# A change to a kernel

A Trainium2 kernel in Tile. Each change is traced through the code before it is run; then its result is given, and at the end why.

## The inputs

From the reference program:

~~~python
kernel_name = 'mk_seq_preln_d4_jaxref_r8_2dfd1f'
~~~

The reference program's inputs, by name, type and shape:

~~~text
L0_attn_x: float32 [4, 1024, 128]
L0_attn_Wq: float32 [128, 128]
L0_attn_Wk: float32 [128, 128]
L0_attn_Wv: float32 [128, 128]
L0_attn_Wb: float32 [128, 8]
L0_attn_ln_w: float32 [128]
L0_attn_ln_b: float32 [128]
L0_ffn_W1: float32 [128, 512]
L0_ffn_b1: float32 [512]
L0_ffn_quantum_phases: float32 [512]
L0_ffn_quantum_weights_real: float32 [512]
L0_ffn_quantum_weights_imag: float32 [512]
L0_ffn_W2: float32 [512, 128]
L0_ffn_b2: float32 [128]
L1_attn_W_Q: float32 [128, 128]
L1_attn_W_KV: float32 [128, 256]
L1_attn_W1: float32 [128, 128]
L1_attn_b1: float32 [128]
L1_attn_W2: float32 [128, 128]
L1_attn_b2: float32 [128]
L1_ffn_gate_w: float32 [128, 8]
L1_ffn_gate_b: float32 [8]
L1_ffn_expert_w: float32 [8, 128, 128]
L1_ffn_expert_b: float32 [8, 128]
L2_attn_Wq: float32 [128, 128]
L2_attn_bq: float32 [128]
L2_attn_Wk: float32 [128, 128]
L2_attn_bk: float32 [128]
L2_attn_Wv: float32 [128, 1024]
L2_attn_bv: float32 [1024]
L2_attn_gamma: float32 [128]
L2_attn_beta: float32 [128]
L2_ffn_W_r: float32 [128, 128]
L2_ffn_W_k: float32 [128, 128]
L2_ffn_W_v: float32 [128, 128]
L2_ffn_mu_r: float32 [128]
L2_ffn_mu_k: float32 [128]
L3_attn_q_w: float32 [128, 128]
L3_attn_k_w: float32 [128, 128]
L3_attn_v_w: float32 [128, 128]
L3_attn_out_w: float32 [128, 128]
L3_attn_out_b: float32 [128]
L3_ffn_w_gate: float32 [8, 128]
L3_ffn_w1: float32 [8, 128, 64]
L3_ffn_w2: float32 [8, 64, 128]
L3_ffn_w3: float32 [8, 128, 64]
L3_ffn_sw1: float32 [128, 128]
L3_ffn_sw2: float32 [128, 128]
L3_ffn_sw3: float32 [128, 128]
L3_ffn_expert_bias: float32 [8]
~~~

## The kernel

This version passes the check below. Parts that the changes do not touch are left out, as marked.

~~~python
import math
from contextlib import ExitStack
import concourse.bass as bass
import concourse.tile as tile
from concourse import mybir
from concourse._compat import with_exitstack
from concourse.masks import make_identity
F32 = mybir.dt.float32
AF = mybir.ActivationFunctionType
ALU = mybir.AluOpType
AX = mybir.AxisListType
PSUM = bass.MemoryType.PSUM
P = 128
NB, SEQ, D = 4, 1024, 128
TPB = SEQ // P
NT = NB * TPB
# ... lines 17 to 20 left out
class Net:
    def __init__(self, ctx, tc, w, out):
# ... lines 23 to 25 left out
        self.const = ctx.enter_context(tc.tile_pool(name="const", bufs=1))
        self.x = self.const.tile([P, NT, D], F32, tag="x", name="x")
        self.xnT = self.const.tile([P, NB * SEQ], F32, tag="xnT", name="xnT")
        self.ident = self.const.tile([P, P], F32, tag="ident", name="ident")
        make_identity(nc, self.ident)
        self.ones = self.const.tile([P, P], F32, tag="ones", name="ones")
        nc.vector.memset(self.ones, 1.0)
        self.eps = self.const.tile([P, 1], F32, tag="eps", name="eps")
        nc.vector.memset(self.eps, EPS)
        self.st0 = self.const.tile([P, NB, TPB, 6], F32, tag="st0", name="st0")
        self.sums = self.const.tile([P, 2, NB, TPB], F32, tag="sums", name="sums")
# ... lines 37 to 41 left out
    def load(self, tag, src, shape):
        t = self.const.tile(shape, F32, tag=tag, name=tag)
        self.nc.sync.dma_start(t, src)
        return t
# ... lines 46 to 57 left out
    def tok(self, t, n=P):
        return self.xnT[:, t * P : t * P + n]
# ... lines 60 to 72 left out
    def layernorm(self, twice=None):
        tc = self.tc
        with tc.tile_pool(name="ln", bufs=2) as pool, tc.tile_pool(name="ln_ps", bufs=4, space=PSUM) as ps:
# ... lines 76 to 79 left out
    def ln_batch(self, pool, ps, b, twice=None):
# ... lines 81 to 141 left out
    def ln_scale(self, pool, ps, b, by, twice=None):
# ... lines 143 to 145 left out
        for n in range(TPB // 4):
            tp = ps.tile([P, 4, P], F32, tag="tp", name="tp")
# ... lines 148 to 155 left out
    def add_bias(self, t, bias):
        xs = self.x[:, t : t + 4, :]
        self.nc.gpsimd.tensor_add(xs, xs, bias.unsqueeze(1).to_broadcast([P, 4, D]))
    def add_four(self, t, ps):
        xs = self.x[:, t : t + 4, :]
# ... lines 161 to 170 left out
    def l0_attn(self):
        nc, tc = self.nc, self.tc
        wkvb, wq, ln_w, ln_b = self.l0
        H, HD, C = 8, 16, 32
        NS, LAG = SEQ // C, 15
        PARTS = (1, 4, 8, 12, 16, 20, 24, 28, 31)
        mm = nc.tensor.matmul
        tok = self.xnT.rearrange("p (c r) -> p c r", r=P)
        with ExitStack() as c_:
# ... lines 180 to 196 left out
            vk = one.tile([P, NS, H, 2 * HD], F32, tag="vk", name="vk")
            beta = one.tile([P, NS, H], F32, tag="beta", name="beta")
            rn = one.tile([P, NS, H], F32, tag="rn", name="rn")
# ... lines 200 to 205 left out
            nc.vector.tensor_copy(pick, self.ident.rearrange("p (j v) -> p j v", j=4)[:, :, 0:HD])
            for S in Ss:
                nc.vector.tensor_scalar_mul(
                    S.rearrange("p g b (j v) -> p (g b) j v", j=4),
                    self.ident.rearrange("p (j v) -> p j v", j=4)[:, :, HD:].unsqueeze(1).to_broadcast([P, 2 * NB, 4, HD]),
# ... lines 211 to 224 left out
            above = one.tile([P, C, C], F32, tag="above", name="above")
# ... lines 226 to 232 left out
            def spread(a):
                return a.unsqueeze(2).to_broadcast([P, H, HD])
            with tc.tile_pool(name="dnl", bufs=NB) as ln, tc.tile_pool(name="dnp", bufs=3, space=PSUM) as pp_, tc.tile_pool(
                name="dnx", bufs=2, space=PSUM
            ) as ps:
                st = [self.stats(ln, self.x[:, b * TPB : (b + 1) * TPB, :], TPB) for b in range(NB)]
                for i in range(TPB):
                    c4 = slice(4 * i, 4 * i + 4)
                    tp = ps.tile([P, NB, P], F32, tag="tp", name="tp")
                    for b in range(NB):
                        xn = ln.tile([P, D], F32, tag="xn", name="xn")
                        self.norm(ln, xn, self.x[:, b * TPB + i, :], *st[b], i)
                        nc.tensor.transpose(tp[:, b, :], xn, self.ident)
                    nc.scalar.copy(
                        tok[:, c4].rearrange("p c (b t) -> p b c t", b=NB), tp.rearrange("p b (c t) -> p b c t", c=4)
                    )
                    for c in (4 * i, 4 * i + 2):
                        c2 = slice(c, c + 2)
                        pp = pp_.tile([P, 2, 512], F32, tag="pp", name="pp")
                        for j in range(2):
                            mm(pp[:, j, 0:264], lhsT=tok[:, c + j], rhs=wkvb, start=True, stop=True)
                        sg = two.tile([P, 2, 136], F32, tag="sg", name="sg")
                        nc.scalar.activation(sg, pp[:, :, 128:264], AF.Sigmoid)
                        v = two.tile([P, 256], F32, tag="pr", name="v", bufs=4).rearrange("p (c d) -> p c d", c=2)
                        nc.vector.tensor_mul(v, pp[:, :, 128:256], sg[:, :, 0:128])
                        nc.scalar.copy(vk[:, c2, :, 0:HD], pp[:, :, 0:128].rearrange("p c (h d) -> p c h d", h=H))
                        nc.vector.tensor_copy(beta[:, c2, :], sg[:, :, 128:136])
                        sh = [P, 2, H, HD]
                        nc.gpsimd.tensor_mul(
                            vk[:, c2, :, HD:], v.rearrange("p c (h d) -> p c h d", h=H),
                            sg[:, :, 128:136].unsqueeze(3).to_broadcast(sh),
                        )
                        sq = two.tile([P, 256], F32, tag="pr", name="sq", bufs=4).rearrange("p (c h d) -> p c h d", c=2, h=H)
# ... lines 266 to 273 stand in the diff
            psm = c_.enter_context(tc.tile_pool(name="dnm", bufs=2, space=PSUM))
            c_.enter_context(tc.manual_schedule())
            sp = psp.tile([P, 2, NB, 64], F32, tag="sp", name="sp")
            z = ups[0].rearrange("p a b -> p (a b)")
# ... lines 278 to 286 stand in the diff
                for g in range(2):
                    for j in range(4):
                        hr = slice(32 * j, 32 * j + 32)
                        mm(sc[:, j, g * P : g * P + P], lhsT=w[hr, g, :], rhs=r[hr, g, :], start=True, stop=True)
                return sc.rearrange("p j (g t) -> p j g t", g=2)
            def flip(c):
                kn = kns[c % len(kns)]
                nc.gpsimd.tensor_mul(kn[:, :, 0:HD], vk[:, c, :, 0:HD], spread(rn[:, c, :]))
                nc.gpsimd.tensor_mul(vk[:, c, :, 0:HD], kn[:, :, 0:HD], spread(beta[:, c, :]))
                tp = ptp.tile([P, 2, 2, P], F32, tag="tp", name="tp")
                for i, t in enumerate((kn, vk[:, c])):
                    for g in range(2):
                        nc.tensor.transpose(
                            tp[:, i, g, :], t[:, 4 * g : 4 * g + 4, :].rearrange("p a b -> p (a b)"), self.ident
                        )
                yield
                kt = two.tile([P, 2, P], F32, tag="kt", name="kt", bufs=LAG + 1)
                nc.scalar.copy(kt, tp[:, 0])
                bt = two.tile([P, 2, P], F32, tag="bt", name="bt", bufs=3)
                nc.scalar.copy(bt, tp[:, 1])
                kT[c] = (kt, bt)
            def gram(c):
                kt, bt = kT[c]
                sc = score(kt, bt, 0)
                yield
                kk = two.tile([P, H, P], F32, tag="kk", name="kk")
                nc.scalar.copy(kk.rearrange("p (j g) t -> p j g t", g=2), sc)
                for b in range(NB):
                    r = slice(C * b, C * b + C)
# ... lines 316 to 319 left out
            def solve(n, part):
# ... lines 321 to 324 left out
                for j in range(PARTS[part], PARTS[part + 1]):
                    yield
                    sh = [P, j, C - 1 - j]
                    pr = two.tile([P, 256], F32, tag="pr", name="pr", bufs=4)
                    pv = pr[:, 0 : sh[1] * sh[2]].rearrange("p (a b) -> p a b", a=sh[1])
                    nc.vector.tensor_mul(
                        pv, T[:, 0:j, j : j + 1].to_broadcast(sh), L[:, j : j + 1, j + 1 :].to_broadcast(sh)
                    )
                    yield
# ... lines 334 to 338 left out
            def by_turns(runs):
                while runs:
                    runs = [r for r in runs if next(r, self) is not self]
                    yield
            def fetch(c):
                tb = tbs[c % len(tbs)]
                for b in range(NB):
                    r = slice(C * b, C * b + C)
                    nc.sync.dma_start(tb[r, :, r], td[c, b].rearrange("h s t -> s h t"))
            def query(n, g):
                if g == 0:
                    qs[n] = two.tile([P, 4, 2, P], F32, tag="qp", name="qp")
                pq = ptp.tile([P, 2, 2, P], F32, tag="tp", name="pq").rearrange("p a b c -> p (a b c)")
                mm(
                    pq, lhsT=wqp[:, 4 * g : 4 * g + 4, :].rearrange("p a b -> p (a b)"),
                    rhs=tok[:, 4 * n : 4 * n + 4], start=True, stop=True,
                )
                nc.scalar.copy(qs[n][:, :, g, :], pq.rearrange("p (c t) -> p c t", c=4))
# ... lines 357 to 380 left out
            def of(n):
                return self.x.rearrange("p (b t) d -> p t b d", b=NB)[:, n]
            def reload(n):
                o = two.tile([P, NB, D], F32, tag="on", name="on", bufs=3)
# ... lines 385 to 398 left out
            def norm(n):
                o, mv, rs = outs.pop(n)
                nc.vector.reciprocal(rs, rs)
                for b in range(NB):
                    nc.vector.scalar_tensor_tensor(o[:, b, :], o[:, b, :], mv[:, b, 0:1], ln_w, ALU.subtract, ALU.mult)
                    xs = of(n)[:, b, :]
# ... lines 405 to 413 left out
            for slot in range(-LAG - 1, NS + 4):
                c = slot
                n, part = divmod(slot + 10, 4)
                cut = by_turns([solve(n - i, part + 4 * i) for i in (1, 0) if 0 <= n - i < NS // 4])
                run = 0 <= c < NS
                ahead = []
                if 0 <= c + 2 < NS:
                    fetch(c + 2)
                for _ in cut:
# ... lines 423 to 428 left out
                if 0 <= c + LAG + 1 < NS:
                    ahead.append(flip(c + LAG + 1))
                if 0 <= c + LAG < NS:
                    ahead.append(gram(c + LAG))
                for step in ahead:
                    next(step)
# ... lines 435 to 438 left out
                for step in ahead[0:1]:
                    next(step, None)
# ... lines 441 to 443 left out
                for step in ahead[1:]:
                    next(step, None)
                if slot - 2 in reloads:
                    root(reloads.index(slot - 2))
                if run:
# ... lines 449 to 454 left out
                    if c + 1 < NS:
                        for j in range(4):
                            r, d = slice(32 * j, 32 * j + HD), slice(HD * j, HD * j + HD)
                            nc.scalar.copy(Ss[(c + 1) % 2][r, :, :, d], sp[r, :, :, d])
                new = apply(c + 1) if 0 <= c + 1 < NS else None
                if run:
# ... lines 461 to 468 left out
                    nc.scalar.copy(ot, oT)
                if new is not None:
                    wus[c + 1] = wu = two.tile([P, 2, P], F32, tag="wu", name="wu")
                    nc.scalar.copy(wu, new)
                if 0 <= c + 2 < NS:
# ... lines 474 to 477 left out
                if run:
# ... lines 479 to 482 left out
                        mm(
                            op[:, g, :], lhsT=ot[:, g, :], rhs=pick.rearrange("p j v -> p (j v)"),
                            start=False, stop=True, skip_group_check=True,
                        )
# ... lines 487 to 492 stand in the diff
                    moments(reloads.index(slot - 1))
                if slot - 2 in reloads:
                    norm(reloads.index(slot - 2))
                if slot - 3 in reloads:
                    next_moments(reloads.index(slot - 3))
    def l0_ffn_load(self):
        W2 = self.w["L0_ffn_W2"]
        self.f0 = dict(
            W1=self.mat("L0_ffn_W1"),
            W2=self.load("L0_ffn_W2", W2.rearrange("(c p) d -> p c d", p=P), [P, 4, D]),
# ... lines 503 to 506 left out
    def turns(self, pool, r, shape):
        nc = self.nc
        n = pool.tile(shape, F32, tag="rnd", name="rnd")
        nc.vector.tensor_scalar(n, r, MAGIC, MAGIC, ALU.add, ALU.subtract)
        nc.vector.tensor_sub(r, r, n)
    def l0_ffn(self, behind):
# ... lines 513 to 516 left out
        with ExitStack() as c_:
# ... lines 518 to 522 left out
            ph = c_.enter_context(tc.tile_pool(name="f0h", bufs=3, space=PSUM))
# ... lines 524 to 528 left out
            def angles():
                nc.vector.tensor_scalar_mul(ang[:, 1, :], f["th"], INV)
                nc.vector.tensor_scalar(ang[:, 2, :], f["th"], INV, 0.25, ALU.mult, ALU.add)
                nc.vector.scalar_tensor_tensor(ang[:, 0, :], f["b1"], 0.1, f["th"], ALU.mult, ALU.add)
# ... lines 533 to 539 left out
            def chunk(n):
                act = two.tile([P, NF, 512], F32, tag="act", name="act")
                for c in range(NF):
                    hp = ph.tile([P, 512], F32, tag="hp", name="hp")
                    nc.tensor.matmul(
                        hp, lhsT=f["W1"][:, c * P : (c + 1) * P], rhs=self.tok(4 * n, 512), start=True, stop=True
# ... lines 546 to 551 left out
                    nc.vector.scalar_tensor_tensor(s, s, co[:, c : c + 1], hp, ALU.mult, ALU.add)
# ... lines 553 to 563 left out
            self.ln_combine(few, self.st0, self.sums[:, 0], self.sums[:, 1])
# ... lines 565 to 593 left out
    def l1_attn(self):
# ... lines 595 to 627 left out
        with tc.tile_pool(name="l1o", bufs=2) as two, tc.tile_pool(name="l1q", bufs=2, space=PSUM) as ps:
            tp = ps.tile([P, D], F32, tag="one", name="tp", bufs=1)
# ... lines 630 to 632 left out
            wp = ps.tile([P, D], F32, tag="one", name="wp", bufs=1)
# ... lines 634 to 636 left out
            b2p = ps.tile([1, D], F32, tag="two", name="b2p", bufs=1)
# ... lines 638 to 640 left out
            bp = ps.tile([P, D], F32, tag="two", name="bp", bufs=1)
# ... lines 642 to 665 left out
    def l1_rounds(self, keep, kT, vT, mask):
# ... lines 667 to 672 left out
        NC = SEQ // CH
        mm = nc.tensor.matmul
        bad = keep.tile([1, 1], mybir.dt.int32, tag="bad", name="bad")
        with ExitStack() as c_:
            one = c_.enter_context(tc.tile_pool(name="rdc", bufs=1))
            two = c_.enter_context(tc.tile_pool(name="rd", bufs=2))
            php = c_.enter_context(tc.tile_pool(name="rdh", bufs=2, space=PSUM))
            pyp = c_.enter_context(tc.tile_pool(name="rdy", bufs=1, space=PSUM))
            ptr = c_.enter_context(tc.tile_pool(name="rdt", bufs=2, space=PSUM))
# ... lines 682 to 694 left out
            class Chunk:
                ident = self.ident
# ... lines 697 to 702 left out
                    self.all = two.tile([P, ITERS + 2, 2, P], F32, tag="all", name="all", bufs=3)
# ... lines 704 to 709 left out
                def k_rows(self):
                    tp = sq(php, "hp")
# ... lines 712 to 868 left out
            tp = ptr.tile([1, NC * 6], F32, tag="tr", name="cp")
# ... lines 870 to 884 left out
    def l1_steps(self, kT, vT):
# ... lines 886 to 889 left out
        with tc.tile_pool(name="stc", bufs=1) as one, tc.tile_pool(name="st", bufs=2) as two, tc.tile_pool(
# ... lines 891 to 902 left out
    def l1_step(self, ps, sb, k, v):
# ... lines 904 to 909 left out
        def step(w, u):
# ... lines 911 to 924 left out
        rp = ps.tile([NB, 4, P], F32, tag="rp", name="rp")
# ... lines 926 to 954 left out
        nc, E = self.nc, 8
# ... lines 956 to 965 left out
        nc.vector.tensor_reduce(r, g, axis=AX.X, op=ALU.max)
        nc.vector.tensor_sub(g, g, rb)
        nc.scalar.activation(g, g, AF.Exp)
        nc.vector.tensor_reduce(r, g, axis=AX.X, op=ALU.add)
# ... lines 970 to 972 left out
    def l1_ffn(self):
        nc, tc = self.nc, self.tc
        gw, gb, ew = self.f1
        E, OWN = 8, 5
        with ExitStack() as c:
# ... lines 978 to 985 left out
            ps = c.enter_context(tc.tile_pool(name="f1p", bufs=2, space=PSUM))
# ... lines 987 to 1011 left out
            def tile_of(t, g):
                xs = self.x[:, t, :]
                eps = []
                for h in range(2):
                    ep = ps.tile([P, 4, D], F32, tag="ep", name="ep", bufs=3)
                    nc.tensor.matmul(
                        ep.rearrange("p a b -> p (a b)"), lhsT=self.tok(t),
                        rhs=ew[:, 4 * h : 4 * h + 4, :].rearrange("p a b -> p (a b)"), start=True, stop=True,
                    )
                    eps.append(ep)
                sc = two.tile([P, E - OWN, D], F32, tag="sc", name="sc")
                for e in range(OWN, E):
                    nc.scalar.mul(sc[:, e - OWN, :], eps[e // 4][:, e % 4, :], g[:, e : e + 1])
                for e in range(OWN):
                    nc.vector.scalar_tensor_tensor(xs, eps[e // 4][:, e % 4, :], g[:, e : e + 1], xs, ALU.mult, ALU.add)
                for e in range(OWN, E):
                    nc.gpsimd.tensor_add(xs, xs, sc[:, e - OWN, :])
# ... lines 1029 to 1045 left out
    def attentions(self):
# ... lines 1047 to 1049 left out
        TURNS = 2 * TPB
        LAG = 11
# ... lines 1052 to 1060 left out
        with ExitStack() as c:
# ... lines 1062 to 1067 left out
            nc.vector.tensor_reduce(wvs, a2["wv"].rearrange("p (d j) -> p d j", j=8), axis=AX.X, op=ALU.add)
            row = one.tile([1, P], F32, tag="row", name="row")
            nc.vector.tensor_reduce(row, a2["bv"].rearrange("p (d j) -> p d j", j=8), axis=AX.X, op=ALU.add)
            vp = sm.tile([P, P], F32, tag="sm", name="vp")
            nc.tensor.matmul(vp, lhsT=self.ones[0:1, :], rhs=row, start=True, stop=True)
# ... lines 1073 to 1077 left out
            M = NB * (two_.G + three.G)
            ends = M * TURNS + LAG + 1
            md = dram.tile([M, 2, 4, 4, P], F32, tag="md", name="md")
            ones = one.tile([1, 4, 32], F32, tag="ones1", name="ones1")
            nc.gpsimd.memset(ones, 0.0)
            nc.gpsimd.memset(ones[:, :, ONE : ONE + 1], 1.0)
            cp = sm.tile([P, 1], F32, tag="sm", name="cp")
            nc.tensor.matmul(
                cp, lhsT=ones.rearrange("p a b -> p (a b)"), rhs=self.ones[0:1, 0:1], start=True, stop=True
            )
            col = one.tile([P, 1], F32, tag="onec", name="onec")
            nc.vector.tensor_copy(col, cp)
            w1 = self.f0["W1"]
# ... lines 1091 to 1096 stand in the diff
            nc.vector.tensor_scalar_mul(wh, wvf, 0.5)
            kring = [one.tile([P, SEQ], F32, tag=f"k{i}", name=f"k{i}") for i in range(3)]
            qring = [one.tile([P, SEQ], F32, tag=f"q{i}", name=f"q{i}") for i in range(3)]
            zero = one.tile([8, 256], F32, tag="zero", name="zero")
            vring = [one.tile([P, TPB * 16, 32], F32, tag=f"v{i}", name=f"v{i}") for i in range(2)]
# ... lines 1102 to 1104 left out
            def ready(i):
                nc.gpsimd.memset(qring[i], 0.0)
                nc.scalar.copy(kring[i], col.to_broadcast([P, SEQ]))
# ... lines 1108 to 1116 left out
            state = [dict(q=qring[m % 3], k=kring[m % 3]) for m in range(M)]
            batch = [dict() for _ in range(2 * NB)]
            for m, st in enumerate(state):
# ... lines 1120 to 1125 left out
            def pair(name):
                return [pap.tile([P, 512], F32, tag="pa", name=name) for _ in range(2)]
# ... lines 1128 to 1134 left out
            def turned(name, src):
                ps = pair(name)
                for i in range(TPB):
                    nc.tensor.transpose(ps[i // 4][:, i % 4 * P : i % 4 * P + P], src(i), self.ident)
                return ps
            def value(n):
                ba = batch[n]
                L, b = ba["L"], ba["b"]
                pv = products("pv", lambda i: self.tok(b * TPB + i), L.wv)
# ... lines 1144 to 1146 left out
                nc.scalar.copy(v[0], pv[0])
# ... lines 1148 to 1150 left out
                row = vrow.rearrange("p (h d) -> p h d", h=L.H).unsqueeze(1).to_broadcast([P, 4, L.H, L.HD])
                v4, p4 = ([t.rearrange("p (i h) d -> p i h d", h=L.H) for t in ts] for ts in (v, pv))
                nc.gpsimd.tensor_add(v4[0], v4[0], row)
                if n < 2:
                    nc.scalar.copy(v[1], pv[1])
# ... lines 1156 to 1158 left out
            def project(n, name):
# ... lines 1160 to 1164 left out
                for i in range(2):
                    nc.tensor.matmul(pp[i], lhsT=w_, rhs=self.tok(b * TPB + 4 * i, 512), start=True, stop=True)
                lo, hi = halves(t)
                if col_ is None:
                    nc.scalar.copy(lo, pp[0])
# ... lines 1170 to 1308 left out
            def at(turn, rnd, what, *args):
                jobs.setdefault((turn, rnd), []).append((what, args))
# ... lines 1311 to 1319 left out
            def heads(n):
                ba = batch[n]
                b, H, HD = ba["b"], 8, 16
                xs = self.x[:, b * TPB : (b + 1) * TPB, :]
                o, sums = ba["o"], ba["s"][0:H]
                rec = two.tile([P, TPB, 16], F32, tag="rec", name="rec")[:, :, 0:H]
                def weights():
                    tp = [t.rearrange("p (r h) -> p r h", r=4) for t in pair("tp")]
# ... lines 1328 to 1332 left out
                def turn():
                    ov = o.rearrange("p (s r) -> p r s", r=8)
                    tp = turned("tp2", lambda r: ov[:, r, :])
# ... lines 1336 to 1344 left out
            def mixed_heads(n):
                ba = batch[n]
                b, H, HD = ba["b"], 16, 8
                o, sums, corr = ba["o"], ba["s"], ba["corr"]
                xs = self.x[:, b * TPB : (b + 1) * TPB, :]
# ... lines 1350 to 1353 left out
                def weights():
                    tp = [t.rearrange("p (i h) -> p i h", i=4) for t in pair("tp")]
# ... lines 1356 to 1361 left out
                def turn():
                    tp = turned("tp2", lambda i: o[:, i * P : i * P + P])
# ... lines 1364 to 1368 left out
                def back():
                    tp = [t.rearrange("p (i d) -> p i d", i=4) for t in turned("tp3", lambda i: att[:, i, :])]
# ... lines 1371 to 1415 left out
            def flip(b, key):
                tp = turned("lt", lambda i: key["xn"][:, i, :])
# ... lines 1418 to 1440 left out
            def receptance(key):
                rp = products("rp", lambda i: key["mr"][:, i * P : i * P + P], wr)
# ... lines 1443 to 1460 left out
            def mix_in(b, key, half):
                xs = self.x[:, b * TPB + 4 * half : b * TPB + 4 * half + 4, :]
# ... lines 1463 to 1502 left out
            for m in range(M):
                t = m * TURNS
# ... lines 1505 to 1510 left out
                if m + 1 < M:
                    for name in ("k", "q"):
                        at(t + (9 if m else 3), 1, spread, m + 1, name)
                at(t + LAG + TURNS + 1, 1, collect, m)
            for i in range(2):
                at((three.first - 2 + 2 * i) * TURNS + LAG + 5, 1, sums_last, i)
# ... lines 1517 to 1520 left out
            for i, (what, args) in enumerate(((project, (1, "k")), (project, (1, "q")), (value, (1,)))):
                at(6 + i, 1, what, *args)
            for i, (what, args) in enumerate(((ready_v, (0,)), (ready_m, ()), (ready, (1,)), (ready, (2,)), (ready_v, (1,)))):
                at(i, 1, what, *args)
            def logits(b):
                pg = bank("pg")[:, 0 : TPB * 8]
                for i in range(TPB):
                    nc.tensor.matmul(
                        pg[:, 8 * i : 8 * i + 8], lhsT=self.tok(b * TPB + i), rhs=self.f3["gate"], start=True, stop=True
# ... lines 1530 to 1545 left out
            ranking = self.route(scratch, 0, 3 * TPB)
            def advance(steps):
                for _ in range(steps):
                    next(ranking, None)
            for b in range(NB - 1):
# ... lines 1551 to 1554 left out
                at(u + 4, 1, variance, key)
                at(u + 5, 1, newton, key)
                at(u + 6, 1, rows, b, key, range(4))
                at(u + 7, 1, rows, b, key, range(4, 8))
                at(u + 11, 1, flip, b, key)
# ... lines 1560 to 1565 stand in the diff
                    flows[n] = self.shared(
                        n, lambda: pap.tile([P, 512], F32, tag="pa", name="sh"),
                        lambda: two.tile([P, 4, 512], F32, tag="es", name="es", bufs=3)[:, 0, :],
                    )
                next(flows[n], None)
            for i, (n, step) in enumerate(
# ... lines 1572 to 1580 stand in the diff
            t = 0
            while t < ends or jobs:
                w = t - LAG
                scans, weighs = t < M * TURNS, 0 <= w < M * TURNS
                do(t, 0)
                if scans and not weighs:
                    scan_alone(t // TURNS, t % TURNS)
                elif weighs:
                    for half in range(2):
                        js = (2 * half, 2 * half + 1)
                        if scans:
                            exps = weigh(w // TURNS, w % TURNS, js, [bank(), bank()])
                            score, reduce = scan(t // TURNS, t % TURNS, 1 - half)
# ... lines 1594 to 1597 left out
                        elif half == 0:
                            banks = [bank(), bank()] + pair("pe")
                            weigh(w // TURNS, w % TURNS, range(4), banks)()
                if 1 <= w <= M * TURNS:
                    gather((w - 1) // TURNS, (w - 1) % TURNS, not scans)
# ... lines 1603 to 1617 left out
            wq=self.mat("L3_attn_q_wT"), wk=self.mat("L3_attn_k_wT"), wv=self.mat("L3_attn_v_wT"),
            wo=self.mat("L3_attn_out_wT"), bo=self.spread("L3_attn_out_b"),
        )
    def l3_ffn_load(self):
        nc = self.nc
# ... lines 1623 to 1631 stand in the diff
    def route(self, alloc, t0, n):
        nc, v, E = self.nc, self.nc.vector, 8
        own = slice(t0, t0 + n)
        g = self.score[:, own, :]
        r = alloc("gr", [P, n])
        rb = r.unsqueeze(2).to_broadcast([P, n, E])
# ... lines 1638 to 1642 left out
        v.tensor_reduce(r, g, axis=AX.X, op=ALU.max)
        v.tensor_sub(g, g, rb)
        nc.scalar.activation(g, g, AF.Exp)
        yield
        v.tensor_reduce(r, g, axis=AX.X, op=ALU.add)
        yield
        v.reciprocal(r, r)
        yield
        v.tensor_mul(g, g, rb)
        yield
        v.tensor_add(s, g, self.f3["bias"].unsqueeze(1).to_broadcast([P, n, E]))
        yield
        two = s.rearrange("p t (g two) -> p t g two", two=2)
        v.tensor_add(gs, two[:, :, :, 0], two[:, :, :, 1])
        yield
        def against(c, s, n_):
            for i in range(n_):
                for q, op in ((slice(0, i), ALU.is_ge), (slice(i + 1, n_), ALU.is_gt)):
                    if q.stop > q.start:
                        sh = [P, n, q.stop - q.start]
                        v.tensor_tensor(c[:, :, i, q], s[:, :, q], s[:, :, i : i + 1].to_broadcast(sh), op)
                        yield
        yield from against(c4, gs, 4)
        v.tensor_reduce(keep, c4, axis=AX.X, op=ALU.add)
        yield
        v.tensor_scalar(keep, keep, 2.0, None, ALU.is_lt)
        yield
        v.tensor_scalar(off, keep, 1.0, BIG, ALU.subtract, ALU.mult)
        yield
        sh = [P, n, 4, 2]
        v.tensor_mul(two, two, keep.unsqueeze(3).to_broadcast(sh))
        yield
        v.tensor_add(two, two, off.unsqueeze(3).to_broadcast(sh))
        yield
        yield from against(c8, s, E)
        v.tensor_reduce(rank, c8, axis=AX.X, op=ALU.add)
        yield
        for j in range(2):
            v.tensor_scalar(self.hot[:, own, j, :], rank, float(j), None, ALU.is_equal)
            yield
        for j in range(2):
            v.tensor_mul(tmp, self.hot[:, own, j, :], g)
            yield
            v.tensor_reduce(self.wt[:, own, j], tmp, axis=AX.X, op=ALU.add)
            yield
    def shared(self, n, bank, room):
        nc, f = self.nc, self.f3
        gp, up = bank(), bank()
        nc.tensor.matmul(gp, lhsT=f["s1"], rhs=self.tok(4 * n, 512), start=True, stop=True)
        nc.tensor.matmul(up, lhsT=f["s3"], rhs=self.tok(4 * n, 512), start=True, stop=True)
        yield
        s = room()
        nc.scalar.activation(s, gp, AF.Tanh, scale=0.5)
        nc.vector.scalar_tensor_tensor(s, s, 1.0, gp, ALU.add, ALU.mult)
        nc.vector.tensor_mul(s, up, s)
        yield
        op = bank()
        for i in range(4):
            nc.tensor.matmul(op[:, i * P : i * P + P], lhsT=s[:, i * P : (i + 1) * P], rhs=self.s2h, start=True, stop=True)
        yield
        xs = self.x[:, 4 * n : 4 * n + 4, :]
        nc.vector.tensor_add(xs, op.rearrange("p (i d) -> p i d", i=4), xs)
    def l3_ffn(self):
        nc, tc, f = self.nc, self.tc, self.f3
        E, HID, Q = 8, 64, NT * 2 // 4
        hot, wt = self.hot, self.wt
        with ExitStack() as c:
            one = c.enter_context(tc.tile_pool(name="f3c", bufs=1))
# ... lines 1711 to 1731 stand in the diff
            past = one.tile([P, NT * 2, E + 1], F32, tag="past", name="past")
# ... lines 1733 to 1794 stand in the diff
            def onehot(eng, q):
                eng.tensor_mul(
                    z[:, q : q + 8], span[:, q : q + 8].unsqueeze(3).to_broadcast(sh),
                    hot.rearrange("p t j e -> p (t j) e")[:, q : q + 8].unsqueeze(2).to_broadcast(sh),
                )
# ... lines 1800 to 1852 stand in the diff
                nc.tensor.matmul(
                    po, lhsT=hT[:, g * E : (g + 1) * E], rhs=f["w2"][:, g, :], start=g == 0, stop=g == E - 1
                )
            nc.vector.tensor_add(self.x[0:E, 0, :], po, self.x[0:E, 0, :])
    def run(self):
# ... lines 1858 to 1861 left out
        self.const = self.ctx.enter_context(tc.tile_pool(name="const2", bufs=1))
# ... lines 1863 to 1870 left out
        for sl in (slice(TPB, 2 * TPB), slice(2 * TPB, 3 * TPB), slice(3 * TPB, 4 * TPB), slice(1, TPB), slice(0, 1)):
# ... lines 1872 to 1901 left out
~~~

## The check

Each version is built for the chip and then run in the instruction-level simulator with its race detector on. The run must end, and the outputs must be finite and agree with the reference within bounds. A version can fail by a data race, a semaphore race, a deadlock, NaN or inf, wrong values, a read of memory that it has not written, or a refusal by the build. The simulator fills memory that was never written with NaN and refuses most reads of bytes that still belong to an earlier tile. Tile gives a tile its slot at its first write; tiles of one tag take their slots in the order in which the code first writes them, while other ready work may be reordered; a deadlock over slots is found when the kernel is built.

## Change 1, to the kernel above

~~~diff
--- before.py
+++ after.py
@@ -266,8 +266,9 @@
                         nc.gpsimd.tensor_mul(sq, vk[:, c2, :, 0:HD], vk[:, c2, :, 0:HD])
                         nc.vector.tensor_reduce(rn[:, c2, :], sq, axis=AX.X, op=ALU.add)
                 nc.scalar.activation(rn, rn, AF.Sqrt)
-                nc.vector.tensor_scalar_max(rn, rn, 1e-12)
-                nc.vector.reciprocal(rn, rn)
+                for cs in (slice(0, 4), slice(4, NS)):
+                    nc.vector.tensor_scalar_max(rn[:, cs, :], rn[:, cs, :], 1e-12)
+                    nc.vector.reciprocal(rn[:, cs, :], rn[:, cs, :])
             psc = c_.enter_context(tc.tile_pool(name="dns", bufs=1, space=PSUM))
             ptp = c_.enter_context(tc.tile_pool(name="dnt", bufs=1, space=PSUM))
             psp = c_.enter_context(tc.tile_pool(name="dnu", bufs=1, space=PSUM))
@@ -278,9 +279,6 @@
             for g in range(2):
                 mm(sp[:, g].rearrange("p a b -> p (a b)"), lhsT=z[:, 0:P], rhs=z, start=g == 0, stop=True, skip_group_check=True)
             kT, qs, Ls, Ts, late = {}, {}, {}, {}, {}
-            for t in range(0, NT, 4):
-                xs = self.x[:, t : t + 4, :]
-                nc.vector.tensor_add(xs, xs, ln_b.unsqueeze(1).to_broadcast([P, 4, D]))
             wide = psc.tile([P, 4, 512], F32, tag="sc", name="wide")
             def score(w, r, use):
                 sc = wide[:, :, 2 * P * use : 2 * P * use + 2 * P]
@@ -487,6 +485,8 @@
                     o = two.tile([P, D], F32, tag="o", name="o")
                     nc.scalar.copy(o, op.rearrange("p g d -> p (g d)"))
                     nc.sync.dma_start(od[:, c * C : (c + 1) * C, :], o)
+                if 0 <= slot < TPB:
+                    nc.gpsimd.tensor_add(of(slot), of(slot), ln_b.unsqueeze(1).to_broadcast([P, NB, D]))
                 if slot in reloads:
                     reload(reloads.index(slot))
                 if slot - 1 in reloads:
@@ -1091,6 +1091,7 @@
             self.score = w1[:, 0 : NT * 8].rearrange("p (t e) -> p t e", e=8)
             self.wt = w1[:, NT * 8 : NT * 10].rearrange("p (t j) -> p t j", j=2)
             self.s2h = w1[:, NT * 10 : NT * 10 + D]
+            self.early = w1[:, NT * 10 + D : NT * 10 + D + 8]
             self.hot = self.f0["W2"].rearrange("p c (a j e) -> p (c a) j e", j=2, e=8)
             nc.vector.tensor_scalar_mul(self.s2h, self.f3["s2"], 0.5)
             wh = one.tile([P, D], F32, tag="wh", name="wh")
@@ -1560,6 +1561,11 @@
                 at(u + 12, 1, logits, b)
             for i in range(12):
                 at(M * TURNS + i, 1, advance, 4)
+            def early_counts():
+                nc.vector.tensor_reduce(
+                    self.early, self.hot[:, 0 : 3 * TPB].rearrange("p t j e -> p e (t j)"), axis=AX.X, op=ALU.add
+                )
+            at(M * TURNS + 11, 1, early_counts)
             flows = {}
             def shared(n, step):
                 if n not in flows:
@@ -1572,9 +1578,8 @@
                 ((0, 0), (1, 0), (0, 1), (0, 2), (1, 1), (2, 0), (0, 3), (1, 2), (2, 1), (1, 3))
             ):
                 at(ends, 1, shared, n, step)
-            for i, (n, step) in ((1, (2, 2)), (3, (3, 0)), (5, (3, 1)), (5, (2, 3)), (7, (3, 2))):
+            for i, (n, step) in ((1, (2, 2)), (3, (2, 3))):
                 at(ends + 3 + i, 1, shared, n, step)
-            self.flow3 = flows
             def do(t, rnd):
                 for what, args in jobs.pop((t, rnd), ()):
                     what(*args)
@@ -1623,9 +1628,12 @@
         w13 = self.const.tile([D, 8, 2, 64], F32, tag="w13", name="w13")
         nc.sync.dma_start(w13[:, :, 0, :], self.w["L3_ffn_w1"].rearrange("e d h -> d e h"))
         nc.sync.dma_start(w13[:, :, 1, :], self.w["L3_ffn_w3"].rearrange("e d h -> d e h"))
+        w2 = self.const.tile([P, 8, D], F32, tag="w2d", name="w2d")
+        for i in range(2):
+            nc.sync.dma_start(w2[64 * i : 64 * i + 64], self.w["L3_ffn_w2"].rearrange("e h d -> h e d"))
         self.f3 = dict(
             gate=self.mat("L3_ffn_w_gateT"), w13=w13,
-            w2=self.load("L3_ffn_w2", self.w["L3_ffn_w2"].rearrange("e h d -> h e d"), [64, 8, D]),
+            w2=w2,
             s1=self.mat("L3_ffn_sw1T"), s2=self.mat("L3_ffn_sw2T"), s3=self.mat("L3_ffn_sw3T"),
             bias=self.spread("L3_ffn_expert_bias"),
         )
@@ -1711,21 +1719,43 @@
             two = c.enter_context(tc.tile_pool(name="f3", bufs=2))
             ps = c.enter_context(tc.tile_pool(name="f3p", bufs=2, space=PSUM))
             c.enter_context(tc.manual_schedule())
-            flows = self.flow3
-            def shared(n, step):
-                if n not in flows:
-                    flows[n] = self.shared(
-                        n, lambda: ps.tile([P, 512], F32, tag="sh", name="sh", bufs=3),
-                        lambda: two.tile([P, 512], F32, tag="s", name="s"),
-                    )
-                next(flows[n], None)
+            flips = ps.tile([P, 2, 2, P], F32, tag="zp", name="zp", bufs=1)
+            def shared(n):
+                gu = ps.tile([P, 2, 512], F32, tag="rp", name="gu")
+                for i, w in enumerate(("s1", "s3")):
+                    nc.tensor.matmul(gu[:, i, :], lhsT=f[w], rhs=self.tok(4 * n, 512), start=True, stop=True)
+                yield
+                s = two.tile([P, 512], F32, tag="s", name="s")
+                v = two.tile([P, 512], F32, tag="v", name="v", bufs=3)
+                nc.scalar.activation(s, gu[:, 0, :], AF.Silu)
+                nc.scalar.copy(v, gu[:, 1, :])
+                nc.gpsimd.tensor_mul(s, s, v)
+                yield
+                op = ps.tile([P, 4, P], F32, tag="sh", name="op")
+                for i in range(4):
+                    nc.tensor.matmul(op[:, i, :], lhsT=s[:, i * P : (i + 1) * P], rhs=f["s2"], start=True, stop=True)
+                yield
+                nc.scalar.copy(v, op.rearrange("p i d -> p (i d)"))
+                xs = self.x[:, 4 * n : 4 * n + 4, :]
+                nc.gpsimd.tensor_add(xs, xs, v.rearrange("p (i d) -> p i d", i=4))
+                yield
             def go(gen, steps):
                 for _ in range(steps):
                     next(gen, None)
+            def hold():
+                nc.tensor.matmul(
+                    flips.rearrange("p a m t -> p (a m t)"), lhsT=self.ones, rhs=self.tok(0, 512), start=True, stop=True
+                )
             def space(tag, shape):
                 return one.tile(shape, F32, tag="rk" + tag, name="rk" + tag)
+            tiny = one.tile([P, 1], F32, tag="tiny", name="tiny")
+            nc.scalar.activation(tiny, self.eps, AF.Sqrt)
             z = one.tile([P, NT * 2, E, E], F32, tag="z", name="z")
             rows = one.tile([P, NT, 2], F32, tag="ri", name="rows")
+            xp = one.tile([P, E, 2, E, E], F32, tag="xp", name="xp")
+            nc.gpsimd.memset(xp, 0.0)
+            for g in range(E):
+                nc.gpsimd.tensor_copy(xp[:, g, :, g, :], self.xnT[:, 0:E].unsqueeze(1).to_broadcast([P, 2, E]))
             nc.gpsimd.iota(
                 rows, pattern=[[2 * P, NT], [1, 2]], base=0, channel_multiplier=2, allow_small_or_imprecise_dtypes=True
             )
@@ -1733,62 +1763,71 @@
             nc.gpsimd.memset(past[:, :, 0:1], 1.0)
             sums = one.tile([P, 4, 4 + E], F32, tag="part", name="sums")
             nc.gpsimd.memset(sums, 0.0)
-            xp = one.tile([P, 15 * E], F32, tag="xp", name="xp")
-            nc.gpsimd.memset(xp, 0.0)
-            nc.gpsimd.tensor_copy(xp[:, 7 * E : 8 * E], self.xnT[:, 0:E])
             b = NB - 1
             self.ln_sums(two, b)
             by = self.ln_moments(two, b)
-            shared(3, 3)
-            pu = ps.tile([E * E, P], F32, tag="pd", name="pu", bufs=1)
+            pu = ps.tile([P, P], F32, tag="pd", name="pu", bufs=1)
             for g in range(E):
                 nc.tensor.matmul(
-                    pu, lhsT=xp[:, (7 - g) * E : (15 - g) * E], rhs=f["w13"][:, g, :, :].rearrange("p a b -> p (a b)"),
+                    pu, lhsT=xp[:, g].rearrange("p k a b -> p (k a b)"), rhs=f["w13"][:, g, :, :].rearrange("p a b -> p (a b)"),
                     start=g == 0, stop=g == E - 1,
                 )
-            u = one.tile([E * E, P], F32, tag="u", name="u")
+            parts = {n: shared(n) for n in range(3, 8)}
+            go(parts[3], 1)
+            u = one.tile([P, P], F32, tag="u", name="u")
             nc.vector.tensor_copy(u, pu)
-            shared(4, 0)
+            hold()
             xn = one.tile([P, TPB, D], F32, tag="xn", name="xn")
             self.ln_rows(xn, b, by)
             for n in range(2):
-                tp = ps.tile([P, 4, P], F32, tag="zp", name="tp")
+                tp = ps.tile([P, 4, P], F32, tag="sh", name="tp")
                 for i in range(4):
                     nc.tensor.transpose(tp[:, i, :], xn[:, 4 * n + i, :], self.ident)
                 if n:
                     nc.vector.tensor_copy(self.tok(b * TPB + 4 * n, 512), tp.rearrange("p a b -> p (a b)"))
                 else:
                     nc.scalar.copy(self.tok(b * TPB + 4 * n, 512), tp.rearrange("p a b -> p (a b)"))
-            shared(4, 1)
+            nc.scalar.activation(tiny, self.eps, AF.Exp)
             pg = ps.tile([P, TPB, E], F32, tag="pd", name="pg", bufs=1)
             for i in range(TPB):
                 nc.tensor.matmul(pg[:, i, :], lhsT=self.tok(b * TPB + i), rhs=f["gate"], start=True, stop=True)
             nc.vector.tensor_copy(self.score[:, b * TPB :, :], pg)
             ranking = self.route(space, b * TPB, TPB)
             go(ranking, 1)
-            shared(4, 2)
-            shared(5, 0)
-            shared(4, 3)
-            shared(5, 1)
-            go(ranking, 14)
-            shared(5, 2)
-            shared(6, 0)
-            shared(5, 3)
-            shared(6, 1)
+            go(parts[4], 1)
+            go(parts[3], 1)
+            go(parts[4], 1)
+            go(parts[3], 1)
+            go(parts[5], 1)
+            go(parts[4], 1)
+            go(parts[5], 1)
+            go(parts[3], 1)
+            go(parts[6], 1)
+            go(parts[5], 1)
+            go(parts[6], 1)
+            go(parts[4], 1)
+            go(parts[7], 1)
+            go(parts[6], 1)
+            go(parts[7], 1)
+            go(parts[5], 1)
+            hold()
             go(ranking, 100)
-            shared(6, 2)
-            shared(7, 0)
-            nc.vector.tensor_reduce(sums[:, 0, 4:], hot.rearrange("p t j e -> p e (t j)"), axis=AX.X, op=ALU.add)
+            nc.vector.tensor_reduce(
+                sums[:, 0, 4:], hot[:, b * TPB :].rearrange("p t j e -> p e (t j)"), axis=AX.X, op=ALU.add
+            )
+            nc.vector.tensor_add(sums[:, 0, 4:], sums[:, 0, 4:], self.early)
             for i in range(3):
                 nc.vector.tensor_add(sums[:, i + 1, 4:], sums[:, i, 4:], sums[:, i, 4 - (1 << i) : 4 - (1 << i) + E])
             ends = ps.tile([P, E], F32, tag="pd", name="ends", bufs=1)
             nc.tensor.matmul(ends, lhsT=self.ones, rhs=sums[:, 3, 4:], start=True, stop=True)
-            shared(7, 1)
+            go(parts[6], 1)
+            go(parts[7], 1)
+            for _ in range(2):
+                hold()
             nc.vector.tensor_tensor(
                 past[:, :, 1:], rows.rearrange("p t j -> p (t j)").unsqueeze(2).to_broadcast([P, NT * 2, E]),
                 ends.unsqueeze(1).to_broadcast([P, NT * 2, E]), ALU.is_ge,
             )
-            shared(7, 2)
             span = one.tile([P, NT * 2, E], F32, tag="span", name="span")
             nc.vector.tensor_sub(span, past[:, :, 0:E], past[:, :, 1:])
             sh = [P, 8, E, E]
@@ -1800,53 +1839,54 @@
             wf = wt.rearrange("p t j -> p (t j)")
             zTs, sgs = {}, {}
             def turn(q):
-                zp = ps.tile([E * E, 4, P], F32, tag="zp", name="zp")
-                for i in range(4):
-                    nc.tensor.transpose(
-                        zp[:, i, :], z[:, 4 * q + i, :, :].rearrange("p a b -> p (a b)"), self.ident
-                    )
-                zTs[q] = zT = two.tile([E * E, 4, P], F32, tag="zT", name="zT")
+                zp = flips[:, q % 2]
+                for m in range(2):
+                    n = 4 * q + 2 * m
+                    nc.tensor.transpose(zp[:, m, :], z[:, n : n + 2, :, :].rearrange("p n a b -> p (n a b)"), self.ident)
+                zTs[q] = zT = two.tile([P, 2, P], F32, tag="zT", name="zT")
                 nc.scalar.copy(zT, zp)
             def pick(q):
-                rp = ps.tile([P, 4, 2, HID], F32, tag="rp", name="rp")
+                rp = ps.tile([P, 2, 512], F32, tag="rp", name="rp")
+                rp = rp[:, :, 0 : 4 * HID].rearrange("p k (m a) -> p k m a", m=2)
                 zT = zTs.pop(q)
-                for i in range(4):
-                    nc.tensor.matmul(
-                        rp[:, i, :, :].rearrange("p a b -> p (a b)"), lhsT=zT[:, i, :], rhs=u, start=True, stop=True
-                    )
-                ri = two.tile([P, 4, 2 * HID], F32, tag="rr", name="ri_")
+                for m in range(2):
+                    for k in range(2):
+                        r = slice(HID * k, HID * k + HID)
+                        nc.tensor.matmul(rp[:, k, m, :], lhsT=zT[r, m, :], rhs=u[r, :], start=True, stop=True)
+                ri = two.tile([P, 2, 2, 2 * HID], F32, tag="rr", name="ri_")
                 nc.vector.tensor_mul(
-                    ri, rp.rearrange("p i a b -> p i (a b)"),
-                    wf[:, 4 * q : 4 * q + 4].unsqueeze(2).to_broadcast([P, 4, 2 * HID]),
+                    ri, rp,
+                    wf[:, 4 * q : 4 * q + 4].rearrange("p (m k) -> p k m", k=2).unsqueeze(3).to_broadcast([P, 2, 2, 2 * HID]),
                 )
-                sgs[q] = sg = two.tile([P, 4, HID], F32, tag="sg", name="sg", bufs=3)
-                nc.scalar.activation(sg, ri[:, :, 0:HID], AF.Silu)
-                nc.gpsimd.tensor_mul(sg, sg, ri[:, :, HID:])
+                sgs[q] = sg = two.tile([P, 2, 2, HID], F32, tag="sg", name="sg", bufs=4)
+                nc.scalar.activation(sg, ri[:, :, :, 0:HID], AF.Silu)
+                nc.gpsimd.tensor_mul(sg, sg, ri[:, :, :, HID:])
             onehot(nc.vector, 0)
-            onehot(nc.gpsimd, 8)
-            ph = ps.tile([HID, E * E], F32, tag="pd", name="ph", bufs=1)
+            onehot(nc.gpsimd, 16)
+            onehot(nc.vector, 8)
+            onehot(nc.gpsimd, 24)
+            ph = ps.tile([P, E * E], F32, tag="pd", name="ph", bufs=1)
             def gathered(q):
                 sg = sgs.pop(q)
-                for i in range(4):
-                    n = 4 * q + i
-                    nc.tensor.matmul(
-                        ph, lhsT=sg[:, i, :], rhs=z[:, n, :, :].rearrange("p a b -> p (a b)"),
-                        start=n == 0, stop=n == NT * 2 - 1,
-                    )
-            for k in range(Q + 3):
+                for m in range(2):
+                    for k in range(2):
+                        n = 4 * q + 2 * m + k
+                        nc.tensor.matmul(
+                            ph[HID * k : HID * k + HID, :], lhsT=sg[:, k, m, :],
+                            rhs=z[:, n, :, :].rearrange("p a b -> p (a b)"), start=n < 2, stop=n >= NT * 2 - 2,
+                        )
+            for k in range(Q + 4):
                 if k < Q:
                     turn(k)
-                    if k % 2 == 0 and k < Q - 4:
-                        onehot(nc.gpsimd, 4 * k + 16)
                 if 1 <= k <= Q:
                     pick(k - 1)
-                if k == 1:
-                    shared(7, 3)
-                if k >= 3:
-                    gathered(k - 3)
-                if k == 0:
-                    shared(6, 3)
-            hT = one.tile([HID, E * E], F32, tag="hT", name="hT")
+                if k in (2, 4, 6, 8):
+                    onehot(nc.vector, 4 * k + 24)
+                if k == 2:
+                    go(parts[7], 1)
+                if k >= 4:
+                    gathered(k - 4)
+            hT = one.tile([P, E * E], F32, tag="hT", name="hT")
             nc.vector.tensor_copy(hT, ph)
             po = ps.tile([E, D], F32, tag="pd", name="po", bufs=1)
             for g in range(E):
~~~

### Trace

1. Inventory.
   - `rn` clamp and reciprocal split into chunks 0:4 and 4:32.
   - The upfront `ln_b` add on `self.x` is removed. A gpsimd add on `of(slot)` for slots 0..7 replaces it.
   - `self.early` = `w1[:, 448:456]`, written by a new job `early_counts`.
   - Flow 3 leaves the attention loop and flow 2 ends earlier.
   - `w2` becomes [128, 8, 128], loaded twice.
   - `l3_ffn` gets `flips` (tag zp, bufs 1), two-bank `rp`, a new `shared`, `hold`, `tiny`, a larger `xp`, a 128-row `u`, paired transposes, row-tiled `pick` and column-tiled `gathered`.

2. `rn`. NS = 1024/32 = 32, so 0:4 and 4:32 cover it once each, with the same two operations in place. Equal values result.

3. `ln_b`. Does anyone read `x` without the bias? `of(n)` is [P, 4, 128] for within-batch tile n. Slots 0..7 give each n once, so all 32 tiles are covered. The `stats` calls read `x` before either version's add. `norm(n)` accumulates into the same tile at reload slot + 2, and addition commutes. `next_moments(n)` comes at reload slot + 3. The `reloads` list is left out, but tile n needs chunks up to 4n+3 written to `od` first, so its reload falls after slot n. The operands are SBUF only, legal on gpsimd, and Tile tracks the overlap.

4. `early`. The columns of `w1` are score 0..255, `wt` 256..319, `s2h` 320..447, early 448..455. Four chunks of 128 give 512 columns, so it fits and overlaps nothing. Is `hot[:, 0:24]` finished when it is reduced? Yields in `route`:
   - up to the `gs` add: 6
   - four-way comparison: 6, total 12
   - through the `off` add: 17
   - eight-way comparison: 14, total 31
   - rank: 32
   - hot: 34
   - weights: 38

   The jobs advance 12*4 = 48 steps, so hot is written by the ninth job. `early_counts` is appended at M*TURNS+11 behind the last advance. `ends` is M*TURNS+12, so the job runs.

5. Attention flows. Flow 2 gets steps 0 and 1 at `ends`, 2 at ends+4 and 3 at ends+6. Flows 0 and 1 complete at `ends`. Flows 3..7 live in `parts`. Groups 0..7 are each done once. Fewer "pa" tiles are requested, and each flow's next step still comes in order.

6. PSUM in `l3_ffn`. `flips` is 512 fp32 = 1 bank. `rp` is [P,2,512] = 2 banks by 2 = 4. `sh` is 1 by 2 = 2. `pd` is 1. The sum is 8, the whole PSUM.

7. SBUF. `xp` grows 480 to 4096 bytes, `v` adds 6144, `zT` drops 2048 and `sg` adds 1024. Growth is about 8.5 KiB, after the attention rings (six of 4 KiB and two of 16 KiB) have closed. The full total cannot be formed, but this is not the peak the printed lines suggest.

8. `parts` order: 3a | 4a 3b 4b 3c 5a 4c 5b 3d 6a 5c 6b 4d 7a 6c 7b 5d | 6d 7c | 7d at k=2. Each part gets four steps. Could a slot cycle form?
   - rp (2): gu5 needs gu3 read at 3b, gu6 needs 4b, gu7 needs 5b, and picks 0 and 1 need 6b and 7b. All are earlier.
   - sh (2): the two `tp` tiles are copied at once. op5 at 5c needs 3d, op6 at 6c needs 4d, op7 at 7c needs 5d. All are earlier.
   - s (2): s5 needs 3c, s6 needs 4c, s7 needs 5c. All are earlier.
   - v (3): v6 at 6b needs 3d, v7 at 7b needs 4d. Both are earlier.
   - pd (1): pu, pg, ends, ph, po are each read before the next write.

   No cycle appears. Whether the hidden layernorm helpers use a tag "v" in `two` is left out.

9. Values in `shared`. Before, 0.5·g·(1+tanh(g/2))·up went through `s2`, its half held in `s2h`. Now it is silu(g)·up through `f["s2"]`, the same function. gpsimd touches only `s`, `v` and `x`; ACT evacuates PSUM. Groups 3, 4 and 5 lie in batches 1 and 2, flipped already. 6a and 7a follow the batch 3 copies into `xnT`. 6d and 7d add to `x` after `ln_rows` read it.

10. `xp` and `u`. `xp[:, g, :, g, :]` is [P,2,8], and flattened (k a b) it is nonzero at 64k+8g+b. So pu[64k+8g+b] holds token b through expert g, duplicated in both halves. The memset covers the zeros beforehand.

11. `flips`. `turn(q)` writes half q%2 while ACT may be reading the other half of the same bank. Is that a collision? The two halves are one tile, and Tile serializes two engines on the same bank within a tensor, so PE waits for ACT's copy. `hold` writes the same tile and nobody reads its product.

12. `pick`. Transposing z[n:n+2] puts n=4q+2m+k at partitions 64k... `zT[r]` and `u[r]` both start at 0 or 64. The two row tiles run concurrently, and the Trainium skill's PSUM page says different row tiles must not write one bank together. Index k of `rp` steps 512 fp32, so k=0 stays in the first bank and k=1 in the second. The suspicion closes. The weight view `(m k) -> k m` selects 4q+2m+k, matching. Shapes are [P,2,2,128].

13. Onehot coverage: 0, 16, 8, 24 before the loop, then 4k+24 = 32, 40, 48, 56 at k = 2, 4, 6, 8. `turn(8)` needs 32, `turn(14)` needs 56 (written at k=8). All are in time. `zT` bufs 2: slot k-2 was read by pick(k-2) at k-1. `sg` bufs 4: sg_{k-1} needs gathered(k-5), emitted at k-1. The last trip, k=19, gathers 15.

14. `gathered`. Two accumulation groups are open in one bank: ph[0:64] starts at n=0, ph[64:128] at n=1. Does the second start clear the first's bits? The skill's PSUM page gives the zero region as bank by the 32-partition quadrants written: 0-1 for k=0, 2-3 for k=1, declared independent. These are column tiles of the same full row span, which may share a bank. Stops come at 62 and 63. How the group check treats this without `skip_group_check` is not shown.

15. Tail. `hT` has both halves, and `w2` is loaded at partitions 0..63 and 64..127, both DMAs writing all of it. K=128 sums the even and odd partial sums, as required. Counts: reduction over `hot[:, 24:]` plus `early` equals the old full reduction, exact in small integers. `tiny` is written twice and read nowhere.

16. Weighing. No certain fault was found. The riskiest access is the pair of interleaved groups in `ph`. It is closed by `ph[HID * k : HID * k + HID, :]` with `start=n < 2`, which keeps the groups in separate quadrants. Remaining doubt lies in the group check and unseen tags. A pass is forecast.

Verdict before the run: it passes the check (chance of passing: 83 in 100).

### Result

The version passed the check. It also gave the right result on a Trainium2 chip.

## Why change 1 passed

A near version deadlocked:

~~~text
DeadlockException: Deadlock detected!
Tile v_27323 (needed by I-27325, InstTensorCopy from kernel.py::1730) is waiting for a slot of tag 'v' (without tag= or offset=, a tile's tag is its name) of pool 'f3' (bufs=2); all of that tag's slots are held by v_27300, v_27305.
If the tiles on a line above must be live at the same time, raise bufs= for their tag or give some of them another tag.
  line 1940, in kernel: with tile.TileContext(nc) as tc:
~~~

From that version to this one:

~~~diff
--- before.py
+++ after.py
@@ -1720,4 +1720,5 @@
             ps = c.enter_context(tc.tile_pool(name="f3p", bufs=2, space=PSUM))
             c.enter_context(tc.manual_schedule())
+            flips = ps.tile([P, 2, 2, P], F32, tag="zp", name="zp", bufs=1)
             def shared(n):
                 gu = ps.tile([P, 2, 512], F32, tag="rp", name="gu")
@@ -1726,5 +1727,5 @@
                 yield
                 s = two.tile([P, 512], F32, tag="s", name="s")
-                v = two.tile([P, 512], F32, tag="v", name="v")
+                v = two.tile([P, 512], F32, tag="v", name="v", bufs=3)
                 nc.scalar.activation(s, gu[:, 0, :], AF.Silu)
                 nc.scalar.copy(v, gu[:, 1, :])
@@ -1743,7 +1744,6 @@
                     next(gen, None)
             def hold():
-                gu = ps.tile([P, 4, P], F32, tag="sh", name="hold")
                 nc.tensor.matmul(
-                    gu.rearrange("p i d -> p (i d)"), lhsT=self.ones, rhs=self.tok(0, 512), start=True, stop=True
+                    flips.rearrange("p a m t -> p (a m t)"), lhsT=self.ones, rhs=self.tok(0, 512), start=True, stop=True
                 )
             def space(tag, shape):
@@ -1821,4 +1821,5 @@
             ends = ps.tile([P, E], F32, tag="pd", name="ends", bufs=1)
             nc.tensor.matmul(ends, lhsT=self.ones, rhs=sums[:, 3, 4:], start=True, stop=True)
+            go(parts[6], 1)
             go(parts[7], 1)
             for _ in range(2):
@@ -1838,5 +1839,4 @@
             wf = wt.rearrange("p t j -> p (t j)")
             zTs, sgs = {}, {}
-            flips = ps.tile([P, 2, 2, P], F32, tag="zp", name="zp", bufs=1)
             def turn(q):
                 zp = flips[:, q % 2]
@@ -1883,7 +1883,5 @@
                 if k in (2, 4, 6, 8):
                     onehot(nc.vector, 4 * k + 24)
-                if k in (2, 4):
-                    go(parts[4 + k // 2], 1)
-                if k == 6:
+                if k == 2:
                     go(parts[7], 1)
                 if k >= 4:
~~~

The tightest place is the life of `v`. `shared` first writes it with `nc.scalar.copy(v, gu[:, 1, :])` in its second step, and reads it last in the `nc.gpsimd.tensor_add` of its fourth. The printed `go` calls run, by part and step, 3b, 4b, 3c, 5a, 4c, 5b, 3d. At 5b the tiles of parts 3 and 4 are both still live, so three slots are needed. `bufs=3` supplies them. After that v6 at 6b follows 3d, and v7 at 7b follows 4d.

The near version omits `bufs=3` and takes the pool's 2. Its message names `v_27323`, needed by `I-27325`, waiting for tag 'v' of pool 'f3' while `v_27300` and `v_27305` hold both slots. By the hunk numbers of the second diff, line 1730 is `nc.scalar.copy(v, gu[:, 1, :])`, and by the printed order the tiles are those of parts 5, 3 and 4. The copy of 5b waits for a release that needs 3d, and the Scalar copy of 3d is issued behind 5b under `manual_schedule()`, so neither can proceed.

The deciding rule, that a tile waiting for a slot whose holders are never released stops the build, comes from the message; the order comes from the code. The build found the cycle, so the near version gave no program.

The other risk, two open groups in `ph`, stays apart by quadrant: `ph[HID * k : HID * k + HID, :]`, as the Trainium skill's PSUM page allows.

The trace in hindsight. The forecast was right. Step 8 decided it: it walked the `go` order and tested v6 against 3d and v7 against 4d with three slots, though it did not say that 5b makes three live at once. Steps 3, 7 and 8 left something to unprinted lines: the `reloads` list, the full SBUF total, and a possible tag "v" in the layernorm helpers. Step 7's view that this is not the space peak was an estimate. The pass settles that the space fits, that no slot cycle remains, and that the simulator accepts the interleaved groups of step 14. The chip run also gave the right values.

To carry over. When generators with staged steps are interleaved under a manual schedule, list for each tag every tile between its first write and its last read at each new first write, and compare the largest count with `bufs`.
